# Two-layer cross-attention block with ternary and FP4-quantised feed-forward layers

A Trainium2 kernel in raw Bass, and a series of changes to it. Each change is traced through the code, then its result is given.

The kernel handles 8 groups of 512 tokens, each as four tiles of 128. In `phase_a` the 16-head attention of one group (`attend`) overlaps the first attention and the start of the first feed-forward layer of the next group (`stage1`, `up`). In `phase_b` the rest of that layer, in slots given by `UPS_AT` and `FILL_AT`, overlaps the gated feed-forward layer of the earlier group (`gate_up`, `hidden`, `quant4`, `out4`). Each engine has its own program over eight PSUM banks and shared SBUF buffers. Semaphores order them: `want` waits for group `g` times the count in `per` plus a position within the group.

## The inputs

The reference program's inputs, by name, type and shape:

~~~text
x: float32 [2, 2048, 512]
ctx_1024: float32 [2, 77, 512]
mask_BxS2_bf0: bool [2, 77]
g_xattn: float32 [2]
g_ffn: float32 [2]
L0_xattn_W: float32 [512, 512]
L0_xattn_b: float32 [512]
L0_ffn_w_up: float32 [2048, 512]
L0_ffn_w_down: float32 [512, 2048]
L1_xattn_Wq: float32 [512, 512]
L1_xattn_bq: float32 [512]
L1_xattn_Wkv: float32 [512, 1024]
L1_xattn_bkv: float32 [1024]
L1_xattn_Wout: float32 [512, 512]
L1_xattn_bout: float32 [512]
L1_ffn_gate_w: float32 [2048, 512]
L1_ffn_up_w: float32 [2048, 512]
L1_ffn_down_w: float32 [512, 2048]
L1_ffn_s_in: float32 [1]
L1_ffn_s_in_down: float32 [1]
~~~

## The kernel

This version passes the check below. Parts that the changes do not touch are left out, as marked.

~~~python
import numpy as np
import concourse.bass as bass
from concourse import mybir
from contextlib import ExitStack
F32, F16, BF16, F8 = mybir.dt.float32, mybir.dt.float16, mybir.dt.bfloat16, mybir.dt.float8e4
U8, U16, U32 = mybir.dt.uint8, mybir.dt.uint16, mybir.dt.uint32
ALU = mybir.AluOpType
ACT = mybir.ActivationFunctionType
AX = mybir.AxisListType
P = 128
B, S, D = 2, 2048, 512
M = 77
F = 2048
KD = D // P
KF = F // P
TILES = 4
T = TILES * P
GROUPS = B * S // T
HEADS, HD = 16, 32
HC = P // HD
NC = HEADS // HC
BLOCK = 16
PIECES = F * D // (P * F)
LN_EPS, RMS_EPS = 1e-5, 1e-8
FP4_MAX, FP8_MAX = 6.0, 448.0
SHRINK = 2.0 ** -14
ROUND8 = 1.5 * 2.0 ** 20
FP4_PIECES = [(n, i) for n in range(3) for i in range(PIECES)]
QUANT_PARTS = 5
# ... lines 30 to 32 left out
LATE_QUANT, LATE_DOWN, LATE_OUT = 2, (4, 5, 6, 7), 8
VAR2_AT = START1[-1] + 7
NORM2_AT = VAR2_AT + 2
T2_AT = NORM2_AT + 1
UPS_A = 8
UP_AT = {T2_AT + 1 + i: i for i in range(UPS_A)}
VAR4_AT = TILES * NC + 1
X4_STEPS = {VAR4_AT + 2: (0, 1), VAR4_AT + 3: (2,), VAR4_AT + 4: (3,), VAR4_AT + 5: (4,)}
STEPS = max(TILES * NC + 10, T2_AT + 1 + UPS_A)
CHUNKS = F // D
UP_SLOTS = TILES * CHUNKS
TILE_AT = (1, 6, 11, 16)
GU_AT = {TILE_AT[t] + n: 4 * t + n for t in range(TILES) for n in range(4)}
QUANT_SLOTS = [TILE_AT[t] + 4 for t in range(TILES - 1)]
UPS_AT = {0: (8,), 1: (9,), 2: (10,), 3: (11,), 5: (12, 13, 14), 7: (15,)}
FILL_AT = {
    0: (("up", 8, (0, 1)),), 1: (("up", 9, (0, 1)),), 2: (("up", 10, (0, 1)),), 3: (("up", 11, (0, 1)),),
    5: (("down", 0, (0, 1)), ("up", 12, (0, 1)), ("down", 1, (0, 1)), ("up", 13, (0, 1)), ("down", 2, (0, 1)),
        ("down", 3, (0, 1)), ("up", 14, (0, 1))),
    6: (("up", 15, (0,)),), 7: (("up", 15, (1,)),), 8: (("down", 4, (0,)),), 9: (("down", 4, (1,)),),
    10: tuple(("down", k, (0, 1)) for k in range(5, 10)), 11: (("down", 10, (0,)),), 12: (("down", 10, (1,)),),
    15: tuple(("down", k, (0, 1)) for k in range(11, 16))}
SLOT_MS, SLOT_RS = {5: 0, 10: 1}, {6: 0, 10: 1}
SLOT_DOWN2 = [7, 11, 15, 16]
SLOT_NORM3 = 17
T3_AT = {17: (0, 1), 18: (2, 3)}
SLOT_Q = TILE_AT[-1] + 4
SLOT_LOAD, SLOT_STORE0, STORE1_AT = 17, SLOT_Q, LATE_OUT + 1
SLOT_STATS1, SLOT_NORM1 = SLOT_Q, SLOT_Q + 2
X4_AT = {0: (0, 1), 1: (2,), 2: (3,), 3: (4,)}
LAST_QUANT_AT = {SLOT_Q: 0, SLOT_Q + 1: 1, SLOT_Q + 3: 2, SLOT_Q + 4: 3}
DOWN4_FIRST, DOWN4_LAST = {QUANT_SLOTS[1]: 0}, {QUANT_SLOTS[2]: 1, SLOT_Q: 2}
OUT4_AT = {TILE_AT[3] + 2: 1, SLOT_Q + NC: 2}
SLOTS = SLOT_Q + NC + 1
TAIL_PARTS = ((0, 1), (2,), (3,), (4,))
PREP_SLOTS = SLOT_STATS1
PREPS = [(m, q) for m in range(len(FP4_PIECES)) for q in range(2, QUANT_PARTS)]
PREP_AT = {s: PREPS[len(PREPS) * s // PREP_SLOTS:len(PREPS) * (s + 1) // PREP_SLOTS] for s in range(PREP_SLOTS)}
POOL_MS = {UPS_A + 5: 0, UP_SLOTS: 1}
ROOT4_AFTER = UPS_A - 2
HT_AFTER = {3: 0, 4: 1, 6: 2, 8: 3}
WT_AT = [16 * (TILES * min(m, 2 * PIECES) + max(m - 2 * PIECES, 0)) for m in range(len(FP4_PIECES) + 1)]
WT_DONE = WT_AT[-1]
RADD = bass.bass_isa.ReduceOp.add
RMAX = bass.bass_isa.ReduceOp.max
def build(nc, x, ctx_t, ctx_n, mask, gates, s_in_r, w0, w0_t, b0_c, w_up_t, w_dn_t, wq, bq_c, wkv, bk_c,
          bv_r, wout, bout_r, gate_w, up_w, down_w, out):
    with ExitStack() as ctx:
        def sb(name, shape, dt):
            return ctx.enter_context(nc.sbuf_tensor(name, shape, dt))
# ... lines 83 to 160 left out
        NB = F // BLOCK
# ... lines 162 to 166 left out
        NW = PIECES * NB
# ... lines 168 to 178 left out
        spare_w = spare.rearrange("p (k d) -> p k d", k=KD)
        hid_w = hid[:, :].rearrange("p (k d) -> p k d", k=KD)
        bank = [ctx.enter_context(nc.psum_tensor(f"bank{i}", [P, D], F32)) for i in range(8)]
        names = ("pool_step pool_const dve_step loaded_small loaded_w0 loaded_w0t loaded_b0 loaded_kv loaded_q "
                 "loaded_o loaded_up loaded_dn loaded_piece0 loaded_piece1 split wout_hi wout_lo ctx_psum ctx_done tern_part tern_done wsum_all "
                 "wmax_part wmax_all piece_read piece_codes wt_done last_turn0 last_turn1 tanh_done").split()
        per = dict(xin=32, var1=2, var2=1, var3=1, var4=2, rstd1=2, rstd2=1, rstd3=1, rstd4=2,
                   xn1=4, xn2=4, xn3=4, tr1=4, tr2=4, tr3=4, xh1=4, xh2=4, xh3=4, xl1=4, xl2=4, xl3=4,
                   sc1=4, nm1=4, ex1=4, p1t=4, p1h=4, p1l=4, o1=4, x1=4,
                   up=16, g32=16, hh=16, hl=16, sq=16, ms=2, rms=2, ht_even=64, ht_odd=64, dn=4, x2=4,
                   qp=4, q32=4, qh=4, ql=4, sc3=16, nm3=16, p3=16, p3t=16, p3h=16,
                   p3l=16, o3=16, on3=4, ott=4, oth=4, otl=4, out3=4, x3=4,
                   xq=2, xqt=32, gu=16, th=16, gate=16, hg=16, hid=16, hq=4, hqt=64, dn4=4,
                   out4=4, stored=32)
        ahead = dict(stored=per["stored"])
        sm = {n: ctx.enter_context(nc.semaphore("p_" + n)) for n in names}
        sg = {n: ctx.enter_context(nc.semaphore("g_" + n)) for n in per}
        def tile_at(n, lag):
            t, c = divmod(n - lag, NC)
            return t if c == NC - 1 and 0 <= t < TILES else None
        def tile1_at(n, lag):
            return START1.index(n - lag) if n - lag in START1 else None
        def state_bank(stage, t):
            return bank[t % 2 + (4 if stage == 2 and t >= 2 else 0)]
        def want_ht(eng, g, t):
            want(eng, ("ht_even", "ht_odd")[t % 2], g, 32 * (t // 2 + 1))
        def want(eng, name, g, k=None):
            eng.wait_ge(sg[name], g * per[name] + (per[name] if k is None else k) + ahead.get(name, 0))
        x_g_ap = x.rearrange("b (g t p) d -> g b p t d", t=TILES // B, p=P)
        out_g_ap = out.rearrange("b (g t p) d -> g b p t d", t=TILES // B, p=P)
        block = ctx.enter_context(nc.Block())
        @block.sync
        def _(sp):
# ... lines 212 to 253 left out
            def turn(m):
                n, i = FP4_PIECES[m]
                sp.wait_ge(sm["piece_codes"], m + 1)
                if n == 2:
                    sp.dma_start_transpose(w_down[:, :, i * P:(i + 1) * P], hq[:, :]).then_inc(sm["wt_done"], 16)
                else:
                    for t in range(TILES):
                        c = TILES * i + t
                        sp.dma_start_transpose((w_gate, w_gup)[n][:, :, c * P:(c + 1) * P],
                                               hq[:, t * D:(t + 1) * D]).then_inc(sm["wt_done"], 16)
            def turn_ht(g, t):
                done = ("ht_even", "ht_odd")[t % 2]
# ... lines 266 to 282 left out
            def turn_x(g, h):
# ... lines 284 to 286 left out
                sp.dma_start_transpose(xqt[:, 2 * h:2 * h + 2].rearrange("p t k c -> p (t k) c"),
                                       hq[:, 2 * h * D:2 * (h + 1) * D]).then_inc(sg["xqt"], 16)
            def turn_h(g, t):
                want(sp, "hq", g, t + 1)
                if t:
                    want(sp, "dn4", g, t)
                sp.dma_start_transpose(hqt[:, :, :], hq[:, :]).then_inc(sg["hqt"], 16)
            def turn_last(g, a):
                want(sp, "hq", g, TILES + a)
                want(sp, "gu", g)
                sp.dma_start_transpose(last_t[:, a * KF // 2:(a + 1) * KF // 2, :],
                                       hq[:, 2 * a * D:2 * (a + 1) * D]).then_inc(sm[f"last_turn{a}"], 16)
            def turns(g, g1):
                turn_x(g, 0)
                if g1 is not None:
# ... lines 302 to 319 left out
        def _(pool):
# ... lines 321 to 323 left out
            eng.memset(powers[:, 1, :], 0.5).then_inc(sm["pool_step"], 1)
            pool.wait_ge(sm["pool_step"], 3)
            eng.affine_select(out=ident[:, :], in_=ident[:, :], compare_op=ALU.not_equal, fill=1.0, base=0,
                              pattern=[[-1, P]], channel_multiplier=1).then_inc(sm["pool_const"], 1)
            pool.wait_ge(sm["wout_hi"], 1)
            eng.tensor_tensor(w_o[1][:, :, :], spare_w, w_o[0][:, :, :], ALU.subtract).then_inc(sm["wout_lo"], 1)
            pool.wait_ge(sm["tern_part"], 2)
            eng.tensor_tensor(wsum[:, 1:2], wsum[:, 1:2], wsum[:, 2:3], ALU.add).then_inc(sm["pool_step"], 1)
            pool.wait_ge(sm["pool_step"], 4)
            for i in (1, 0):
                if i == 0:
                    pool.wait_ge(sm["tern_part"], 3)
                eng.partition_all_reduce(red[:, i:i + 1], wsum[:, i:i + 1], P, RADD).then_inc(sm["wsum_all"], 1)
            def root(stage, g):
                want(pool, f"var{stage}", g)
                eng.tensor_tensor(rstd[:, 0, :], ve[:, 0, :], powers[:, 0, :], ALU.pow).then_inc(sg[f"rstd{stage}"], 1)
            def root1(g, a):
                want(pool, "var1", g, a + 1)
                ts = slice(2 * a, 2 * a + 2)
                eng.tensor_tensor(rstd[:, 0, ts], ve[:, 0, ts], powers[:, 0, ts], ALU.pow).then_inc(sg["rstd1"], 1)
            def root4(g, a):
                want(pool, "var4", g, a + 1)
                eng.tensor_tensor(rstd[:, 1, 2 * a:2 * a + 2], ve[:, 1, 2 * a:2 * a + 2], powers[:, 0, 0:2],
                                  ALU.pow).then_inc(sg["rstd4"], 1)
            def phase_a(g3, g1):
                if g1 is not None:
                    root1(g1, 1)
                    want(pool, "var2", g1)
                    eng.tensor_tensor(sdev[:, :, :], ve2[:, :, :], powers[:, :, :], ALU.pow).then_inc(sg["rstd2"], 1)
                if g3 is not None:
                    root4(g3, 0)
            def phase_b(g, s4):
                for s in range(UP_SLOTS):
                    t, n = divmod(s, CHUNKS)
                    ns = slice(n * D, (n + 1) * D)
                    want(pool, "hh", g, s + 1)
                    if t >= 2 and n == 0:
                        want_ht(pool, g, t - 2)
                    eng.tensor_tensor(hn[1][:, t % 2, ns], g32[:, s % 2, :], hn[0][:, t % 2, ns],
                                      ALU.subtract).then_inc(sg["hl"], 1)
                    if s4 is not None and s == ROOT4_AFTER:
                        root4(s4, 1)
                    if s + 1 in POOL_MS:
                        a = POOL_MS[s + 1]
                        want(pool, "ms", g, a + 1)
                        ts = slice(2 * a, 2 * a + 2)
                        eng.tensor_tensor(rms[:, ts], ms[:, ts], powers[:, 1, ts], ALU.pow).then_inc(sg["rms"], 1)
                root(3, g)
                if g + 1 < GROUPS:
                    root1(g + 1, 0)
            root1(0, 0)
            phase_a(None, 0)
            pool.wait_ge(sm["wmax_all"], 3)
            eng.partition_all_reduce(red[:, 2:5], wmax[:, :], P, RMAX).then_inc(sm["wsum_all"], 1)
            phase_b(0, None)
            for g in range(GROUPS - 1):
                phase_a(g, g + 1)
                phase_b(g + 1, g)
            g = GROUPS - 1
            phase_a(g, None)
            root4(g, 1)
        @block.scalar
        def _(act):
# ... lines 387 to 404 left out
            def stage1(g, n):
                if (u := tile1_at(n, 1)) is not None:
                    x_hi(1, g, u)
                if (u := tile1_at(n, 3)) is not None:
                    want(act, "nm1", g, u + 1)
                    eng.activation(p1[:, u % 2, :], bank[u % 2][:, 0:M], ACT.Exp, bias=nm1[:, u:u + 1],
                                   accum_out=rs1[:, u:u + 1]).then_inc(sg["ex1"], 1)
                if (u := tile1_at(n, 4)) is not None:
                    want(act, "p1t", g, u + 1)
                    eng.activation(pt1[0][:, u % 2, :], bank[u % 2][0:M, P:2 * P], ACT.Copy).then_inc(sg["p1h"], 1)
                if n == T2_AT + 1:
                    for t in range(TILES):
                        x_hi(2, g, t)
            def up(g, s):
                t, n = divmod(s, CHUNKS)
                want(act, "up", g, s + 1)
                if s >= 2:
                    want(act, "hl", g, s - 1)
                eng.activation(g32[:, s % 2, :], bank[s % 2][:, :], ACT.Gelu).then_inc(sg["g32"], 1)
                if t >= 2 and n == 0:
                    want_ht(act, g, t - 2)
                eng.activation(hn[0][:, t % 2, n * D:(n + 1) * D], bank[s % 2][:, :], ACT.Gelu).then_inc(sg["hh"], 1)
                want(act, "g32", g, s + 1)
                eng.activation(sq[:, :], g32[:, s % 2, :], ACT.Square,
                               accum_out=ssq[:, t, n:n + 1]).then_inc(sg["sq"], 1)
            def tanh4(g, u):
                want(act, "gate", g, u + 1)
                if u >= 2:
                    want(act, "hid", g, u - 1)
                eng.activation(th[:, u % 2, :], bank[4][:, :], ACT.Tanh, scale=half_cg[:, :]).then_inc(sg["th"], 1)
            def silu4(g, u):
                want(act, "gate", g, u + 1)
                if u >= 2:
                    want(act, "hid", g, u - 1)
                eng.activation(th[:, u % 2, :], bank[4][:, :], ACT.Silu, scale=cg[:, :]).then_inc(sg["th"], 1)
            def query(g, c):
                want(act, "qp", g, c + 1)
                if c >= 2:
                    want(act, "ql", g, c - 1)
                eng.activation(q32[:, c % 2, :], bank[2 + c % 2][:, :], ACT.Identity,
                               bias=bq[:, c:c + 1]).then_inc(sg["q32"], 1)
                eng.activation(qt[0][:, c, :], bank[2 + c % 2][:, :], ACT.Identity,
                               bias=bq[:, c:c + 1]).then_inc(sg["qh"], 1)
            def powers_of(g, n):
                want(act, "nm3", g, n + 1)
# ... lines 450 to 457 left out
            def attend(g, n):
                if 2 <= n <= TILES * NC + 1:
                    m = n - 2
                    want(act, "p3t", g, m + 1)
                    if m >= 2:
                        want(act, "o3", g, m - 1)
                    eng.activation(pt3[0][0:M, m % 2], bank[6 + m % 2][0:M, :].rearrange("p (h t) -> p h t", h=HC),
                                   ACT.Copy).then_inc(sg["p3h"], 1)
                if 0 < n < TILES * NC:
                    powers_of(g, n)
                t = tile_at(n, 6)
                if t is not None:
                    want(act, "ott", g, t + 1)
                    if t:
                        want(act, "out3", g, t)
                    eng.activation(ot[0], bank[3][:, :].rearrange("p (k t) -> p k t", k=KD),
                                   ACT.Copy).then_inc(sg["oth"], 1)
# ... lines 475 to 478 left out
            def store(g, b):
                want(act, "out4", g, 2 * b + 2)
                eng.dma_start(out_g_ap[g, b], x3[:, 2 * b:2 * b + 2, :]).then_inc(sg["stored"], 16)
            def phase_a(g3, g1):
                for n in range(STEPS):
                    if g1 is not None:
                        stage1(g1, n)
                    if g3 is not None:
                        attend(g3, n)
                    if g3 and n == STORE1_AT:
                        store(g3 - 1, 1)
                    if g1 is not None and n in UP_AT:
                        up(g1, UP_AT[n])
            def phase_b(g, s4):
                for s in range(SLOTS):
                    if s4 is not None and s in GU_AT:
                        tanh4(s4, GU_AT[s])
                    for u in UPS_AT.get(s, ()):
                        up(g, u)
                    if s == SLOT_LOAD and g + 1 < GROUPS:
                        load_x(g + 1)
                    for t in T3_AT.get(s, ()):
                        x_hi(3, g, t)
                    if s == SLOT_STORE0 and s4 is not None:
                        store(s4, 0)
                    if s == SLOT_Q + NC - 1:
                        powers_of(g, 0)
                    if SLOT_Q <= s < SLOT_Q + NC:
                        query(g, s - SLOT_Q)
# ... lines 508 to 519 left out
        def _(dve):
# ... lines 521 to 544 left out
            settle()
            eng.memset(th[0:1, 0, 0:1], 0.0).then_inc(sm["ctx_done"], 1)
            dve.wait_ge(sm["ctx_psum"], 2)
            for c in range(KD):
# ... lines 549 to 557 left out
            settle()
            eng.tensor_tensor(w_q[1][:, :, :], hid_w, w_q[0][:, :, :], ALU.subtract).then_inc(sm["split"], 1)
            dve.wait_ge(sm["loaded_kv"], 5 * 16)
            dve.wait_ge(sm["tanh_done"], 1)
# ... lines 562 to 588 left out
            for b in range(B):
# ... lines 590 to 592 left out
                settle()
            eng.memset(th[0:1, 0, 0:1], 0.0).then_inc(sm["ctx_done"], 1)
            for n, i, w, name, stages in ((1, 1, w_dn, "loaded_dn", stage_dn), (2, 0, w_up, "loaded_up", [stage_w])):
                dve.wait_ge(sm[name], 16 * len(stages))
# ... lines 597 to 623 left out
            def norm(stage, g, src, tiles=range(TILES)):
                want(dve, f"rstd{stage}", g, 1 + tiles[0] // 2 if stage == 1 else None)
                scale = rstd[:, 0, :]
                if stage == 2:
                    scale = sdev[:, 0, :]
                    done(eng.tensor_tensor(rn[:, :], sdev[:, 1, :], scale, ALU.mult))
                    settle()
                    done(eng.tensor_scalar(rn[:, :], rn[:, :], RMS_EPS, None, ALU.add))
                    settle()
                    done(eng.reciprocal(rn[:, :], rn[:, :]))
                    settle()
                    done(eng.tensor_tensor(rn[:, :], rn[:, :], scale, ALU.mult))
                    settle()
                    scale = rn[:, :]
                for t in tiles:
                    eng.tensor_scalar(xn[:, t, :], src[:, t, :], mv[:, 0, t, 0:1], scale[:, t:t + 1],
                                      ALU.subtract, ALU.mult).then_inc(sg[f"xn{stage}"], 1)
            def x_lo(stage, g, t):
                want(dve, f"xh{stage}", g, t + 1)
                sl = slice(t * P, (t + 1) * P)
                eng.tensor_tensor(xt[1][:, :, sl], state_bank(stage, t)[:, :].rearrange("p (k t) -> p k t", k=KD),
                                  xt[0][:, :, sl], ALU.subtract).then_inc(sg[f"xl{stage}"], 1)
            def stats1(g):
                want(dve, "xin", g)
                for t in (0, 1):
                    tile_stats(1, g, xin, t)
                norm_stats(1, g, (0, 1))
            def stage1(g, n):
                if n in STATS1_AT:
                    for t in STATS1_AT[n]:
                        tile_stats(1, g, xin, t)
                    if STATS1_AT[n][-1] == TILES - 1:
                        norm_stats(1, g, (2, 3))
                if n == NORM1_AT:
                    norm(1, g, xin, (2, 3))
                if (u := tile1_at(n, 1)) is not None:
                    x_lo(1, g, u)
                if (u := tile1_at(n, 2)) is not None:
                    want(dve, "sc1", g, u + 1)
                    eng.tensor_reduce(nm1[:, u:u + 1], bank[u % 2][:, 0:M], AX.X, ALU.max,
                                      negate=True).then_inc(sg["nm1"], 1)
                if (u := tile1_at(n, 4)) is not None:
                    want(dve, "p1h", g, u + 1)
                    eng.tensor_tensor(pt1[1][:, u % 2, :], bank[u % 2][0:M, P:2 * P], pt1[0][:, u % 2, :],
                                      ALU.subtract).then_inc(sg["p1l"], 1)
                    done(eng.reciprocal(rr1[:, u:u + 1], rs1[:, u:u + 1]))
                if (u := tile1_at(n, 5)) is not None:
                    settle()
                    want(dve, "o1", g, u + 1)
                    eng.scalar_tensor_tensor(xin[:, u, :], bank[u % 2][:, :], rr1[:, u:u + 1],
                                             xin[:, u, :], ALU.mult, ALU.add).then_inc(sg["x1"], 1)
                if (u := tile1_at(n, 6)) is not None:
                    want(dve, "x1", g, u + 1)
                    tile_stats(2, g, xin, u)
                if n == VAR2_AT:
                    norm_stats(2, g)
                if n == NORM2_AT:
                    norm(2, g, xin)
                if n == T2_AT + 1:
                    for t in range(TILES):
                        x_lo(2, g, t)
            def mean_square(g, a):
                ts = slice(2 * a, 2 * a + 2)
                want(dve, "sq", g, UP_SLOTS // 2 * (a + 1))
                done(eng.tensor_reduce(ms[:, ts], ssq[:, ts, :], AX.X, ALU.add))
                settle()
                eng.tensor_scalar(ms[:, ts], ms[:, ts], 1.0 / F, None, ALU.mult).then_inc(sg["ms"], 1)
            def root_scale(g, a):
                ts = slice(2 * a, 2 * a + 2)
                want(dve, "rms", g, a + 1)
                done(eng.tensor_scalar(rr2[:, ts], rms[:, ts], RMS_EPS, None, ALU.add))
                settle()
# ... lines 696 to 703 left out
            def down2_stats(g, t):
                down2(g, t)
                want(dve, "x2", g, t + 1)
                tile_stats(3, g, xb, t)
            def block_scales(peaks, sc, ex, sr, sc_b, scale, gain):
                settle()
                done(eng.tensor_scalar(sc, peaks, scale, FP8_MAX, ALU.mult, ALU.min))
# ... lines 711 to 726 left out
                done(eng.tensor_scalar(sr, sr, gain, None, ALU.mult))
            def quantise(src, scale, gain, parts, last, piece=None, tiles=range(TILES)):
                nt = len(tiles)
                bs, fs = (slice(tiles[0] * n, (tiles[0] + nt) * n) for n in (NB // 4, D))
                peaks, sc_, ex_, sr_ = (a[:, bs] for a in (amax, sc, ex, sr))
                sc_b_ = sc_b[:, 2 * bs.start:2 * bs.stop]
                if piece is not None:
                    sr_, sc_b_ = kept[piece], scale_b[piece]
                code, hq_ = code_all[:, fs], hq[:, fs]
                tops = src.bitcast(BF16).rearrange("p (n two) -> p n two", two=2)[:, :, 1]
                blocks = src.rearrange("p (b j) -> p b j", j=BLOCK)
                nb = NB // 4 * nt
                if 0 in parts:
                    done(eng.tensor_reduce(peaks, blocks, AX.X, ALU.max, apply_absolute_value=True))
                if 1 in parts:
                    block_scales(peaks, sc_, ex_, sr_, sc_b_, scale, gain)
                if 2 in parts:
                    settle()
                    done(eng.tensor_tensor(blocks, blocks, sr_.unsqueeze(2).to_broadcast([P, nb, BLOCK]), ALU.mult))
                if 3 in parts:
                    settle()
                    top = FP4_MAX * SHRINK
                    ins = eng.tensor_scalar(code, tops, top, -top, ALU.min, ALU.max)
                    if piece is not None:
                        ins.then_inc(sm["piece_read"], 1)
                        dve.wait_ge(sm["piece_read"], piece + 1)
                    else:
                        done(ins)
                        settle()
                    done(eng.tensor_scalar(code.bitcast(U16), code.bitcast(U16), 0.5, 2.0 ** -9, ALU.add, ALU.mult))
                    settle()
                    done(eng.tensor_scalar(code.bitcast(U16), code.bitcast(U16), 2.0 ** 9, None, ALU.mult))
                if 4 in parts:
                    settle()
                    pairs, hq_pairs = (a.rearrange("p (b i two) -> p b i two", i=BLOCK // 2, two=2) for a in (code, hq_))
                    wide = sc_b_.rearrange("p (b two) -> p b two", two=2).unsqueeze(2).to_broadcast([P, nb, BLOCK // 2, 2])
                    eng.tensor_tensor(hq_pairs, pairs, wide, ALU.mult).then_inc(last, 1)
            def x4(g, a):
# ... lines 765 to 768 left out
                settle()
            def quant_x4(g, a, parts):
                src = xb[:, 2 * a:2 * a + 2, :].rearrange("p t d -> p (t d)")
                quantise(src, x_sc[:, :], x_g[:, :], parts, sg["xq"], tiles=(2 * a, 2 * a + 1))
            def hidden(g, u, buf=hid):
                n = u % 4
                want(dve, "th", g, u + 1)
                eng.scalar_tensor_tensor(th[:, u % 2, :], th[:, u % 2, :], 1.0, bank[4][:, :], ALU.add,
                                         ALU.mult).then_inc(sg["hg"], 1)
                want(dve, "hg", g, u + 1)
                want(dve, "gu", g, u + 1)
                eng.tensor_tensor(buf[:, n * D:(n + 1) * D], th[:, u % 2, :], bank[5][:, :], ALU.mult).then_inc(sg["hid"], 1)
            def hidden_last(g, u, buf):
                n = u % 4
                want(dve, "th", g, u + 1)
                want(dve, "gu", g, u + 1)
                eng.tensor_tensor(buf[:, n * D:(n + 1) * D], th[:, u % 2, :], bank[5][:, :], ALU.mult).then_inc(sg["hid"], 1)
            def quant4(g, t, parts, buf=hid):
                want(dve, "hid", g, 4 * t + 4)
                if QUANT_PARTS - 1 in parts:
                    if t:
                        want(dve, "hqt", g, 16 * t)
                    else:
                        want(dve, "xqt", g)
                quantise(buf[:, :], h_sc[:, :], h_g[:, :], parts, sg["hq"])
            def out4(g, t, b=7):
                want(dve, "dn4", g, t + 1)
                eng.scalar_tensor_tensor(x3[:, t, :], bank[b][:, :], kd[:, :], x3[:, t, :], ALU.mult,
                                         ALU.add).then_inc(sg["out4"], 1)
            def prepare(m, q):
                n, i = FP4_PIECES[m]
                if q == PREPS[0][1]:
                    if i == 0:
                        block_scales(kept_w[n], th[:, 0, :], th[:, 1, :], kept_w[n], scale_w[n],
                                     wsc[:, n:n + 1], wg[:, n:n + 1])
                    j = len(FP4_PIECES) + m
                    dve.wait_ge(sm[f"loaded_piece{m % 2}"], 16 * (j // 2 + 1))
# ... lines 806 to 812 left out
            def attend(g, n):
                t = tile_at(n, 5)
                if t is not None:
                    want(dve, "o3", g, NC * t + NC)
                    if t:
                        want(dve, "ott", g, t)
                    eng.tensor_tensor(on3[:, :].rearrange("p (h e) -> p h e", h=HEADS),
                                      bank[2][:, :].rearrange("p (h e) -> p h e", h=HEADS),
                                      rr3[:, :].unsqueeze(2).to_broadcast([P, HEADS, HD]),
                                      ALU.mult).then_inc(sg["on3"], 1)
                if 2 <= n < TILES * NC:
                    row_max(g, n)
                if 3 <= n <= TILES * NC + 2:
                    m = n - 3
                    want(dve, "p3h", g, m + 1)
                    eng.tensor_tensor(pt3[1][0:M, m % 2], bank[6 + m % 2][0:M, :].rearrange("p (h t) -> p h t", h=HC),
                                      pt3[0][0:M, m % 2], ALU.subtract).then_inc(sg["p3l"], 1)
                t = tile_at(n, 3)
                if t is not None:
                    want(dve, "p3", g, NC * t + NC)
                    done(eng.reciprocal(rr3[:, :], rs3[:, t % 2, :]))
                    settle()
                t = tile_at(n, 7)
                if t is not None:
                    want(dve, "oth", g, t + 1)
                    eng.tensor_tensor(ot[1], bank[3][:, :].rearrange("p (k t) -> p k t", k=KD), ot[0],
                                      ALU.subtract).then_inc(sg["otl"], 1)
                t = tile_at(n, 9)
                if t is not None:
                    want(dve, "out3", g, t + 1)
                    if t == 0:
                        want(dve, "stored", g - 1)
                    eng.scalar_tensor_tensor(x3[:, t, :], bank[3][:, :], tg[:, 1:2], xb[:, t, :],
                                             ALU.mult, ALU.add).then_inc(sg["x3"], 1)
                    want(dve, "x3", g, t + 1)
                    tile_stats(4, g, x3, t)
                if n == VAR4_AT:
                    norm_stats(4, g, (0, 1))
                if n == min(X4_STEPS):
                    x4(g, 0)
                if n in X4_STEPS:
                    quant_x4(g, 0, X4_STEPS[n])
            def phase_a(g3, g1):
                for n in range(STEPS):
                    if g3 is not None:
                        attend(g3, n)
                    if g3 and n == LATE_QUANT:
                        quant4(g3 - 1, TILES - 1, (4,))
                    if g3 and n == LATE_OUT:
                        out4(g3 - 1, TILES - 1, 3)
                    if g1 is not None:
                        stage1(g1, n)
            def phase_b(g, s4):
                if s4 is not None:
                    norm_stats(4, s4, (2, 3))
                for s in range(SLOTS):
                    if s in SLOT_DOWN2[:-1] and s4 is None:
# ... lines 870 to 872 left out
                        norm_stats(3, g)
                    if s == SLOT_NORM3:
                        norm(3, g, xb)
                    if s4 is not None and s in X4_AT:
                        if 0 in X4_AT[s]:
                            x4(s4, 1)
                        elif s in GU_AT:
                            hidden(s4, GU_AT[s])
                        quant_x4(s4, 1, X4_AT[s])
                    for t in T3_AT.get(s - 1, ()):
                        x_lo(3, g, t)
                    if s4 is not None and s in GU_AT and s not in X4_AT:
                        hidden(s4, GU_AT[s])
                    if s == SLOT_STATS1 and g + 1 < GROUPS:
                        stats1(g + 1)
                    if SLOT_Q < s <= SLOT_Q + NC:
                        c = s - SLOT_Q - 1
                        want(dve, "qh", g, c + 1)
                        eng.tensor_tensor(qt[1][:, c, :], q32[:, c % 2, :], qt[0][:, c, :],
                                          ALU.subtract).then_inc(sg["ql"], 1)
                    if s == SLOT_NORM1 and g + 1 < GROUPS:
                        norm(1, g + 1, xin, (0, 1))
                    if s == SLOT_Q + NC - 1:
                        row_max(g, 0)
                        row_max(g, 1)
                    if s4 is None:
                        if s in SLOT_MS:
                            mean_square(g, SLOT_MS[s])
                        for m, q in PREP_AT.get(s, []):
                            prepare(m, q)
                    if s4 is not None:
                        if s in QUANT_SLOTS:
# ... lines 905 to 917 left out
                        if s in OUT4_AT:
                            out4(s4, OUT4_AT[s])
                    if s in SLOT_RS:
                        root_scale(g, SLOT_RS[s])
            def block_maxima(m):
                n, i = FP4_PIECES[m]
                dve.wait_ge(sm[f"loaded_piece{m % 2}"], 16 * (m // 2 + 1))
                eng.tensor_reduce(kept[m], piece_in[m % 2].rearrange("p (b j) -> p b j", j=BLOCK),
                                  AX.X, ALU.max, apply_absolute_value=True).then_inc(sm["wmax_part"], 1)
            stats1(0)
            norm(1, 0, xin, (0, 1))
            for n in range(STEPS):
                stage1(0, n)
                if n % 2 == 0 and n // 2 < len(FP4_PIECES):
                    block_maxima(n // 2)
            dve.wait_ge(sm["wmax_part"], len(FP4_PIECES))
            for n in range(3):
                eng.tensor_reduce(wmax[:, n:n + 1], kept_w[n], AX.X, ALU.max).then_inc(sm["wmax_all"], 1)
            dve.wait_ge(sm["wsum_all"], 3)
            def scalar(out, a, b, op, c=None, op1=None):
                done(eng.tensor_scalar(out, a, b, c, op, op1) if op1 is not None else eng.tensor_scalar(out, a, b, None, op))
                settle()
            done(eng.reciprocal(wgl[:, :], red[:, 2:5]))
            settle()
            scalar(wgl[:, :], wgl[:, :], FP8_MAX * FP4_MAX, ALU.mult)
# ... lines 943 to 970 left out
            bufs = (hid, xin[:, :, :].rearrange("p t d -> p (t d)"))
            def quant_tail(t, parts):
                want(dve, "hid", g, 4 * t + 4)
                if QUANT_PARTS - 1 in parts:
                    if t:
                        want(dve, "hqt", g, 16 * t)
                    else:
                        want(dve, "xqt", g)
                quantise(bufs[t % 2], hs_sc[:, :], hs_g[:, :], parts, sg["hq"])
            def quant_last(a, parts):
                want(dve, "hid", g, 4 * TILES - 2 + 2 * a)
                if QUANT_PARTS - 1 in parts:
                    want(dve, "hqt", g, 16 * (TILES - 1))
                quantise(bufs[1][:, 2 * a * D:2 * (a + 1) * D], hs_sc[:, :], hs_g[:, :], parts, sg["hq"],
                         tiles=(2 * a, 2 * a + 1))
            for t in range(TILES):
                for n in range(4):
                    hidden_last(g, 4 * t + n, bufs[t % 2])
                    if t:
                        quant_tail(t - 1, TAIL_PARTS[n])
                    else:
                        quant_x4(g, 1, TAIL_PARTS[n])
                    if t > 1 and n == 2:
                        out4(g, t - 2)
            quant_last(0, range(QUANT_PARTS - 1))
            quant_last(0, (QUANT_PARTS - 1,))
            quant_last(1, range(QUANT_PARTS))
            for t in (TILES - 2, TILES - 1):
                out4(g, t)
        @block.tensor
        def _(pe):
# ... lines 1002 to 1042 left out
            def stage1(g, n):
                if (u := tile1_at(n, 2)) is not None:
                    b = u // 2
                    want(pe, "xl1", g, u + 1)
                    sl = slice(u * P, (u + 1) * P)
                    product(bank[u % 2][:, 0:M],
                            [pr for k in range(KD) for pr in ((xt[0][:, k, sl], keys0[0][:, k, b, :]),
                                                              (xt[0][:, k, sl], keys0[1][:, k, b, :]),
                                                              (xt[1][:, k, sl], keys0[0][:, k, b, :]))]
                            + [(row_one[:, :], crow[:, b, :])]).then_inc(sg["sc1"], 1)
                if (u := tile1_at(n, 3)) is not None:
                    want(pe, "ex1", g, u + 1)
                    tr(bank[u % 2][0:M, P:2 * P], p1[:, u % 2, :], ident[:, :]).then_inc(sg["p1t"], 1)
                if (u := tile1_at(n, 5)) is not None:
                    b = u // 2
                    want(pe, "p1l", g, u + 1)
                    product(bank[u % 2][:, :], [(pt1[0][:, u % 2, :], vals0[0][:, b, :]),
                                                (pt1[0][:, u % 2, :], vals0[1][:, b, :]),
                                                (pt1[1][:, u % 2, :], vals0[0][:, b, :])]).then_inc(sg["o1"], 1)
                if (u := tile1_at(n, 0)) is not None:
                    x_t(1, g, u)
                if n == T2_AT:
                    for t in range(TILES):
                        x_t(2, g, t)
                if n in UP_AT:
                    up(g, UP_AT[n])
            def up(g, s, halves=(0, 1)):
                t, n = divmod(s, CHUNKS)
                if 0 not in halves:
# ... lines 1072 to 1084 left out
                if 1 in halves:
                    last.then_inc(sg["up"], 1)
            def down(g, t, q, first, halves=(0, 1)):
                if q == 0 and 0 in halves:
                    want_ht(pe, g, t)
# ... lines 1090 to 1092 left out
                        want(pe, *(("on3", g - 1) if t == 0 else ("x3", g - 1)))
                for f in [4 * q + 2 * h + j for h in halves for j in range(2)]:
                    for i in range(2):
                        last = mm(bank[2 + t % 2][:, :], ht[i][:, t % 2, f, :], w_dn[:, f, :],
                                  start=(f == 0 and i == 0), stop=(f == KF - 1 and i == 1))
                if q == 3 and 1 in halves:
                    last.then_inc(sg["dn"], 1)
            def gate_up(g, u):
                t, n = divmod(u, 4)
                ns = slice(n * D, (n + 1) * D)
                for i, (w, read) in enumerate(((w_gate, "hg"), (w_gup, "hid"))):
                    if u:
                        want(pe, "th" if read == "hg" and g == GROUPS - 1 else read, g, u)
                    if n == 0 and t % 2 == 0 and i == 0:
                        want(pe, "xqt", g, 16 * (t // 2 + 1))
                    if u == 0 and i == 0:
                        want(pe, "p3", g)
                        if g + 1 < GROUPS:
                            want(pe, "xl2", g + 1)
                    last = product(bank[4 + i][:, :], [(xqt[:, t, k, :], w[:, k, ns]) for k in range(KD)])
                    last.then_inc(sg["gate" if i == 0 else "gu"], 1)
            def down4(g, t):
                want(pe, *(("out4", g, t) if t else ("p3l", g)))
                want(pe, "hqt", g, 16 * (t + 1))
                product(bank[7][:, :], [(hqt[:, k, :], w_down[:, k, :]) for k in range(KF)]).then_inc(sg["dn4"], 1)
            def late_down(g, q):
                if q == 0:
# ... lines 1120 to 1123 left out
                if q == 3:
                    last.then_inc(sg["dn4"], 1)
            def query(g, c):
                if c >= 2:
# ... lines 1128 to 1149 left out
            def attend(g, n):
# ... lines 1151 to 1187 left out
                if t is not None:
                    want(pe, "otl", g, t + 1)
                    product(bank[3][:, :],
# ... lines 1191 to 1193 left out
                            + [(row_one[:, :], borow[:, :])]).then_inc(sg["out3"], 1)
            def phase_a(g3, g1):
                for n in range(STEPS):
                    if g3 is not None:
                        attend(g3, n)
                    if g1 is not None:
                        stage1(g1, n)
                    if g3 and n in LATE_DOWN:
                        late_down(g3 - 1, LATE_DOWN.index(n))
# ... lines 1203 to 1239 left out
            for k in range(KF):
                if k % (KF // 2) == 0:
                    pe.wait_ge(sm[f"last_turn{2 * k // KF}"], 16)
                last = mm(bank[7][:, :], last_t[:, k, :], w_down[:, k, :], start=(k == 0), stop=(k == KF - 1))
            last.then_inc(sg["dn4"], 1)
def kernel(x, ctx_1024, mask_BxS2_bf0, g_xattn, g_ffn, L0_xattn_W, L0_xattn_b, L0_ffn_w_up, L0_ffn_w_down,
           L1_xattn_Wq, L1_xattn_bq, L1_xattn_Wkv, L1_xattn_bkv, L1_xattn_Wout, L1_xattn_bout,
# ... lines 1247 to 1268 left out
    for name, a in arrays.items():
        a = np.ascontiguousarray(a)
        ins[f"in_{name}"] = a
        args[name] = nc.dram_tensor(f"in_{name}", a.shape, mybir.dt.from_np(a.dtype), kind="ExternalInput").ap()
    out = nc.dram_tensor("out_x", (B, S, D), F32, kind="ExternalOutput").ap()
# ... lines 1274 to 1276 left out
~~~

## The check

Each version is built for the chip and then run in the instruction-level simulator with its race detector on. The run must end, and the outputs must be finite and agree with the reference within bounds. A version can fail by a data race (a PSUM bank conflict among them), a semaphore race, a deadlock, NaN or inf, wrong values, a read of memory that it has not written, or a refusal by the build. The simulator fills memory that was never written with NaN and refuses most reads of bytes that still belong to an earlier tile.

## Change 1, to the kernel above

This one passes the check and is taken as given; some later changes start from it.

~~~diff
--- before.py
+++ after.py
@@ -48,9 +48,9 @@
 FILL_AT = {
     0: (("up", 8, (0, 1)),), 1: (("up", 9, (0, 1)),), 2: (("up", 10, (0, 1)),), 3: (("up", 11, (0, 1)),),
     5: (("down", 0, (0, 1)), ("up", 12, (0, 1)), ("down", 1, (0, 1)), ("up", 13, (0, 1)), ("down", 2, (0, 1)),
-        ("down", 3, (0, 1)), ("up", 14, (0, 1))),
-    6: (("up", 15, (0,)),), 7: (("up", 15, (1,)),), 8: (("down", 4, (0,)),), 9: (("down", 4, (1,)),),
-    10: tuple(("down", k, (0, 1)) for k in range(5, 10)), 11: (("down", 10, (0,)),), 12: (("down", 10, (1,)),),
+        ("up", 14, (0, 1)), ("down", 3, (0, 1)), ("up", 15, (0, 1))),
+    7: (("down", 4, (0, 1)),), 9: (("down", 5, (0, 1)),),
+    10: tuple(("down", k, (0, 1)) for k in range(6, 11)),
     15: tuple(("down", k, (0, 1)) for k in range(11, 16))}
 SLOT_MS, SLOT_RS = {5: 0, 10: 1}, {6: 0, 10: 1}
 SLOT_DOWN2 = [7, 11, 15, 16]
~~~

## Change 2, on top of change 1

This one passes the check and is taken as given; a later change starts from it.

~~~diff
--- before.py
+++ after.py
@@ -42,9 +42,10 @@
 CHUNKS = F // D
 UP_SLOTS = TILES * CHUNKS
 TILE_AT = (1, 6, 11, 16)
+TANH_UNITS = 4
 GU_AT = {TILE_AT[t] + n: 4 * t + n for t in range(TILES) for n in range(4)}
 QUANT_SLOTS = [TILE_AT[t] + 4 for t in range(TILES - 1)]
-UPS_AT = {0: (8,), 1: (9,), 2: (10,), 3: (11,), 5: (12, 13, 14), 7: (15,)}
+UPS_AT = {0: (8,), 1: (9,), 2: (10,), 3: (11,), 5: (12, 13, 14, 15)}
 FILL_AT = {
     0: (("up", 8, (0, 1)),), 1: (("up", 9, (0, 1)),), 2: (("up", 10, (0, 1)),), 3: (("up", 11, (0, 1)),),
     5: (("down", 0, (0, 1)), ("up", 12, (0, 1)), ("down", 1, (0, 1)), ("up", 13, (0, 1)), ("down", 2, (0, 1)),
@@ -188,7 +189,7 @@
                    up=16, g32=16, hh=16, hl=16, sq=16, ms=2, rms=2, ht_even=64, ht_odd=64, dn=4, x2=4,
                    qp=4, q32=4, qh=4, ql=4, sc3=16, nm3=16, p3=16, p3t=16, p3h=16,
                    p3l=16, o3=16, on3=4, ott=4, oth=4, otl=4, out3=4, x3=4,
-                   xq=2, xqt=32, gu=16, th=16, gate=16, hg=16, hid=16, hq=4, hqt=64, dn4=4,
+                   xq=2, xqt=32, gu=16, th=16, gate=16, hg=TANH_UNITS, hid=16, hq=4, hqt=64, dn4=4,
                    out4=4, stored=32)
         ahead = dict(stored=per["stored"])
         sm = {n: ctx.enter_context(nc.semaphore("p_" + n)) for n in names}
@@ -492,7 +493,7 @@
             def phase_b(g, s4):
                 for s in range(SLOTS):
                     if s4 is not None and s in GU_AT:
-                        tanh4(s4, GU_AT[s])
+                        (tanh4 if GU_AT[s] < TANH_UNITS else silu4)(s4, GU_AT[s])
                     for u in UPS_AT.get(s, ()):
                         up(g, u)
                     if s == SLOT_LOAD and g + 1 < GROUPS:
@@ -778,7 +779,7 @@
                 want(dve, "hg", g, u + 1)
                 want(dve, "gu", g, u + 1)
                 eng.tensor_tensor(buf[:, n * D:(n + 1) * D], th[:, u % 2, :], bank[5][:, :], ALU.mult).then_inc(sg["hid"], 1)
-            def hidden_last(g, u, buf):
+            def hidden_whole(g, u, buf=hid):
                 n = u % 4
                 want(dve, "th", g, u + 1)
                 want(dve, "gu", g, u + 1)
@@ -790,7 +791,8 @@
                         want(dve, "hqt", g, 16 * t)
                     else:
                         want(dve, "xqt", g)
-                quantise(buf[:, :], h_sc[:, :], h_g[:, :], parts, sg["hq"])
+                scale, gain = (h_sc, h_g) if 4 * t < TANH_UNITS else (hs_sc, hs_g)
+                quantise(buf[:, :], scale[:, :], gain[:, :], parts, sg["hq"])
             def out4(g, t, b=7):
                 want(dve, "dn4", g, t + 1)
                 eng.scalar_tensor_tensor(x3[:, t, :], bank[b][:, :], kd[:, :], x3[:, t, :], ALU.mult,
@@ -882,7 +884,7 @@
                     for t in T3_AT.get(s - 1, ()):
                         x_lo(3, g, t)
                     if s4 is not None and s in GU_AT and s not in X4_AT:
-                        hidden(s4, GU_AT[s])
+                        (hidden if GU_AT[s] < TANH_UNITS else hidden_whole)(s4, GU_AT[s])
                     if s == SLOT_STATS1 and g + 1 < GROUPS:
                         stats1(g + 1)
                     if SLOT_Q < s <= SLOT_Q + NC:
@@ -985,7 +987,7 @@
                          tiles=(2 * a, 2 * a + 1))
             for t in range(TILES):
                 for n in range(4):
-                    hidden_last(g, 4 * t + n, bufs[t % 2])
+                    hidden_whole(g, 4 * t + n, bufs[t % 2])
                     if t:
                         quant_tail(t - 1, TAIL_PARTS[n])
                     else:
@@ -1102,7 +1104,10 @@
                 ns = slice(n * D, (n + 1) * D)
                 for i, (w, read) in enumerate(((w_gate, "hg"), (w_gup, "hid"))):
                     if u:
-                        want(pe, "th" if read == "hg" and g == GROUPS - 1 else read, g, u)
+                        if read == "hg" and (g == GROUPS - 1 or u > TANH_UNITS):
+                            want(pe, "th", g, u)
+                        else:
+                            want(pe, read, g, u)
                     if n == 0 and t % 2 == 0 and i == 0:
                         want(pe, "xqt", g, 16 * (t // 2 + 1))
                     if u == 0 and i == 0:
~~~

## Change 3, to the kernel above

~~~diff
--- before.py
+++ after.py
@@ -927,6 +927,8 @@
             stats1(0)
             norm(1, 0, xin, (0, 1))
             for n in range(STEPS):
+                if n == T2_AT + 1:
+                    x_lo(2, 0, 0)
                 stage1(0, n)
                 if n % 2 == 0 and n // 2 < len(FP4_PIECES):
                     block_maxima(n // 2)
~~~

The change adds a call of `x_lo(2, 0, 0)` to the vector engine's opening loop, just before `stage1` at step `T2_AT + 1`. Two things are to be checked: whether the increments of `xl2` in group 0 match `per["xl2"]` and the waits counted from it, and whether every read of `bank[0]` and write of tile 0 in `xt[1]` is ordered against the tensor engine's use of them.

At `n == T2_AT + 1`, `stage1` runs `x_lo(2, g, t)` for all four tiles, which matches `xl2=4`. The new call makes five increments in group 0. For group 1, `want(pe, "xl2", g + 1)` in `gate_up` asks for 8, which 5 + 3 reach while tile 3 is still to be read from `bank[5]`, a bank that `gate_up` then writes. The count is wrong.

Both calls for tile 0 read `bank[0]`, write `xt[1]` columns 0 to 127, and wait only for `xh2` at 1. The step is `START1[-1]` + 11, so the `tile1_at` lags, 6 or less, select no tile between them. The first write signals only `xl2`, which no printed vector line waits on. The Trainium skill's page "VectorE: DVE Perf Modes" says the drain between vector instructions is no data fence.

The two writes to `xt[1]` are therefore unordered, a data race in group 0, before `gate_up` asks for the count. Where both read the same `bank[0]`, they store the same values, so the clash of the two writes alone changes no data.

Verdict: it fails with a data race.

Result: the version failed with a data race.

~~~text
RaceCondition: Single-core race (core 0)
WRITE(xt1) without proper synchronization with prior op WRITE(xt1) which is DVE instruction #158, but this WRITE is only synchronized with DVE instructions through #153.
Prior Instruction I-3969 : DVE TensorTensor wait:S[g_xh2]>=1 out=[dt.float16@xt1_set:[[2048, 128], [512, 4], [1, 128]]] in=[dt.float32@bank0_set:[[512, 128], [1, 512]], dt.float16@xt0_set:[[2048, 128], [512, 4], [1, 128]]] op=AluOpType.subtract  update:S[g_xl2]++1
Current Instruction I-3971 : DVE TensorTensor wait:S[g_xh2]>=1 out=[dt.float16@xt1_set:[[2048, 128], [512, 4], [1, 128]]] in=[dt.float32@bank0_set:[[512, 128], [1, 512]], dt.float16@xt0_set:[[2048, 128], [512, 4], [1, 128]]] op=AluOpType.subtract  update:S[g_xl2]++1
~~~

## Change 4, on top of change 2

~~~diff
--- before.py
+++ after.py
@@ -372,6 +372,10 @@
                 root(3, g)
                 if g + 1 < GROUPS:
                     root1(g + 1, 0)
+                for c in range(NC):
+                    want(pool, "qh", g, c + 1)
+                    eng.tensor_tensor(qt[1][:, c, :], q32[:, c % 2, :], qt[0][:, c, :],
+                                      ALU.subtract).then_inc(sg["ql"], 1)
             root1(0, 0)
             phase_a(None, 0)
             pool.wait_ge(sm["wmax_all"], 3)
@@ -493,7 +497,7 @@
             def phase_b(g, s4):
                 for s in range(SLOTS):
                     if s4 is not None and s in GU_AT:
-                        (tanh4 if GU_AT[s] < TANH_UNITS else silu4)(s4, GU_AT[s])
+                        tanh4(s4, GU_AT[s])
                     for u in UPS_AT.get(s, ()):
                         up(g, u)
                     if s == SLOT_LOAD and g + 1 < GROUPS:
@@ -681,7 +685,7 @@
                 if n == NORM2_AT:
                     norm(2, g, xin)
                 if n == T2_AT + 1:
-                    for t in range(TILES):
+                    for t in range(1, TILES):
                         x_lo(2, g, t)
             def mean_square(g, a):
                 ts = slice(2 * a, 2 * a + 2)
@@ -856,6 +860,8 @@
                     quant_x4(g, 0, X4_STEPS[n])
             def phase_a(g3, g1):
                 for n in range(STEPS):
+                    if g1 is not None and n == T2_AT + 1:
+                        x_lo(2, g1, 0)
                     if g3 is not None:
                         attend(g3, n)
                     if g3 and n == LATE_QUANT:
@@ -887,11 +893,6 @@
                         (hidden if GU_AT[s] < TANH_UNITS else hidden_whole)(s4, GU_AT[s])
                     if s == SLOT_STATS1 and g + 1 < GROUPS:
                         stats1(g + 1)
-                    if SLOT_Q < s <= SLOT_Q + NC:
-                        c = s - SLOT_Q - 1
-                        want(dve, "qh", g, c + 1)
-                        eng.tensor_tensor(qt[1][:, c, :], q32[:, c % 2, :], qt[0][:, c, :],
-                                          ALU.subtract).then_inc(sg["ql"], 1)
                     if s == SLOT_NORM1 and g + 1 < GROUPS:
                         norm(1, g + 1, xin, (0, 1))
                     if s == SLOT_Q + NC - 1:
@@ -929,6 +930,8 @@
             stats1(0)
             norm(1, 0, xin, (0, 1))
             for n in range(STEPS):
+                if n == T2_AT + 1:
+                    x_lo(2, 0, 0)
                 stage1(0, n)
                 if n % 2 == 0 and n // 2 < len(FP4_PIECES):
                     block_maxima(n // 2)
~~~

The change moves the `qt[1]` subtraction to the Pool engine, issues stage 2 `x_lo` for tile 0 earlier, and calls `tanh4` for all units in the scalar engine's `phase_b`. Two things are to be checked: whether `th` holds what `hidden_whole` expects for units from `TANH_UNITS` upward, and whether Pool's waits before the `ql` increments can be met without work that needs `ql`.

`tanh4` writes `ACT.Tanh` of `bank[4]` times `half_cg` into `th`. Only `hidden` completes that into a gate: its `scalar_tensor_tensor` adds 1.0 and multiplies by `bank[4]`. `hidden_whole` does a single `tensor_tensor`, `th` times `bank[5]`, so it needs the whole silu(cg·x), with x for `bank[4]`, already in `th`. The vector loop still chooses by `GU_AT[s] < TANH_UNITS`, sending units 0 to 3 to `hidden` and 4 to 15 to `hidden_whole`. For those 12 units in groups 0 to 6, `hid` becomes tanh(cg·x/2) times `bank[5]`: the added one and the factor cg·x/2 are lost. `th` and `hid` are still incremented once a unit, so no wait stops it.

Pool's loop follows `root(3, g)` and `root1(g + 1, 0)`, neither of which waits for `ql`. It wants `qh` 1 to 4; `query` wants `ql` only at 1 for c = 2 and at 2 for c = 3, after `qh` 1 and 2 are posted. That place holds.

The program ends, but `quant4` and `out4` carry the wrong gate for three tiles of four into the output.

Verdict: it gives wrong values.

Result: the version gave wrong values.

~~~text
output 0 (2, 2048, 512): relative error 2.526e-02 (under 2e-2 is asked for); farthest at (1, 628, 201): -6.81890869140625 for -2.2206974029541016
~~~

## Change 5, on top of change 1

~~~diff
--- before.py
+++ after.py
@@ -42,9 +42,10 @@
 CHUNKS = F // D
 UP_SLOTS = TILES * CHUNKS
 TILE_AT = (1, 6, 11, 16)
+TANH_UNITS = 4
 GU_AT = {TILE_AT[t] + n: 4 * t + n for t in range(TILES) for n in range(4)}
 QUANT_SLOTS = [TILE_AT[t] + 4 for t in range(TILES - 1)]
-UPS_AT = {0: (8,), 1: (9,), 2: (10,), 3: (11,), 5: (12, 13, 14), 7: (15,)}
+UPS_AT = {0: (8,), 1: (9,), 2: (10,), 3: (11,), 5: (12, 13, 14, 15)}
 FILL_AT = {
     0: (("up", 8, (0, 1)),), 1: (("up", 9, (0, 1)),), 2: (("up", 10, (0, 1)),), 3: (("up", 11, (0, 1)),),
     5: (("down", 0, (0, 1)), ("up", 12, (0, 1)), ("down", 1, (0, 1)), ("up", 13, (0, 1)), ("down", 2, (0, 1)),
~~~

The change has the scalar engine run `up` for unit 15 in slot 5 after unit 14, and adds a constant `TANH_UNITS` that nothing reads. Two things are to be checked: whether the scalar engine's wait on `up` for unit 15 can be met before it reaches `tanh4` of slot 6, and whether the `hl` and `ht_odd` waits still guard `g32` and `hn[0]` against early reuse.

In the version it starts from, slot 5 of `FILL_AT` ends with `("up", 15, (0, 1))`, whose second half raises `up` to 16. `GU_AT` covers slots 1 to 4 and 6 to 9, so slot 5 has no `gate_up`, and no `hg` or `hid` count from slot 6 stands before unit 15. The `down` units there, 0 to 3, belong to tile 0; their `want_ht` concerns units 0 to 3, which scalar `phase_a` ran. The scalar engine issues units 12, 13 and 14 before it wants `up` 16, so that count comes without `tanh4` of slot 6.

For unit 15, `want(act, "hl", g, s - 1)` asks for 14, Pool's subtraction of unit 13, which reads `g32[:, 1, :]`. Before unit 13 Pool wants `ms` 1; `SLOT_MS` puts that `mean_square` in slot 5, where it wants `sq` 8 and stands behind `hidden` for units 0 to 3, whose `th` the scalar engine raised in slots 1 to 4. Unit 15 overwrites the quarter of `hn[0][:, 1]` that held unit 7. Unit 12, earlier in the slot, waited for `ht_odd` 32, tile 1's transposes, and `hl` 14 includes Pool's read of unit 7. Both buffers stay guarded.

Verdict: it passes the check.

Result: the version passed the check.
